# A change to a kernel

A Trainium2 kernel in Tile. Each change is traced through the code before it is run; then its result is given, and at the end why.

## The inputs

The reference program's inputs, by name, type and shape:

~~~text
L0_attn_x: float32 [1, 8192, 512]
L0_attn_W_in: float32 [512, 1536]
L0_attn_b_in: float32 [1536]
L0_attn_short_w: float32 [1536, 3]
L0_attn_short_b: float32 [1536]
L0_attn_W1: float32 [3, 64]
L0_attn_b1: float32 [64]
L0_attn_f1: float32 [64]
L0_attn_W2: float32 [64, 64]
L0_attn_b2: float32 [64]
L0_attn_f2: float32 [64]
L0_attn_W3: float32 [64, 512]
L0_attn_b3: float32 [512]
L0_attn_filter_bias: float32 [512]
L0_attn_W_out: float32 [512, 512]
L0_attn_b_out: float32 [512]
L0_ffn_controller: float32 [512, 32, 4]
L0_ffn_f1: float32 [512, 32, 4, 32]
L0_ffn_bias: float32 [32, 4, 32]
L0_ffn_f2: float32 [32, 4, 32, 512]
~~~

## The kernel

This version passes the check below.

~~~python
import math
from contextlib import ExitStack
import numpy as np
import concourse.bacc as bacc
import concourse.bass as bass
import concourse.tile as tile
from concourse import mybir
from concourse._compat import with_exitstack
from concourse.bass_utils import run_bass_kernel_spmd
from concourse.masks import make_identity
F32 = mybir.dt.float32
AF = mybir.ActivationFunctionType
ALU = mybir.AluOpType
AX = mybir.AxisListType
P = 128
L, D = 8192, 512
HID = 64
E, S, F = 32, 4, 32
ES = E * S
T = E
NCT = D // P
N1, N2 = 128, 64
TB = 512
NTB = L // TB
BT = 1024
NT = BT // P
NG = BT // T
NBLK = L // BT
EQ = 8
EPS = 1e-5
C1 = 6.28125
C2 = float(np.float32(np.floor((2 * math.pi - C1) * 2**22) / 2**22))
C3 = float(np.float32(2 * math.pi - C1 - C2))
ROUND = 1.5 * 2.0**23
PI = float(np.nextafter(np.float32(math.pi), np.float32(0)))
def shape_constants():
    k1, n1 = np.arange(N1) + 0.25, np.arange(N1)
    k2, n2 = np.arange(N2), np.arange(N2)
    a = 2 * np.pi * np.outer(n1, k1) / N1
    c_in = np.stack([np.cos(a), np.sin(a)], 1)
    t = 2 * np.pi * n2[:, None, None] * (k1[None, :, None] + N1 * k2[None, None, :]) / L
    co, si = np.cos(t), np.sin(t)
    c_mid = np.concatenate([np.stack([co, si], 2), np.stack([-si, co], 2)], 0)
    b = 2 * np.pi * np.outer(k2, n2) / N2
    co, si = np.cos(b), np.sin(b)
    c_back = np.stack([np.stack([co, -si], 1), np.stack([si, co], 1)], 1)
    c_back = np.tile(c_back, (2, 1, 1, 1))
    f = 2 * np.pi * k1[:, None, None] * (N2 * n1[None, None, :] + n2[None, :, None]) / L
    c_out = np.stack([np.cos(f), np.sin(f)], 2) / L
    pos = np.arange(L, dtype=np.float32)
    time = pos / np.float32(L - 1)
    phase = np.float32(0.0001) * (np.float32(2.0 * math.pi) * pos / np.float32(L))
    pe = np.stack([time, np.cos(phase), -np.sin(phase)], 0)
    pe = pe[:, ::-1].reshape(3, N1, N2).transpose(0, 2, 1)
    pe = pe.reshape(3, 2, L // 2).transpose(1, 0, 2).reshape(6, L // 2)
    negt = -time[::-1].reshape(N1, N2)
    dmax, dmin = math.log(0.01) / 0.3, math.log(0.01) / 1.5
    delta = np.abs(np.linspace(dmax, dmin, D))
    mask = np.kron(np.eye(S), np.ones((F, NG)))
    consts = {
        "c_in": c_in,
        "c_mid": c_mid,
        "c_back": c_back,
        "c_out": c_out,
        "pe": pe,
        "negt": negt,
        "delta": np.tile(delta, (P, 1)),
        "tie": np.tile(np.linspace(0.0, 1e-6, T), (P, 1)),
        "emask": np.tile(mask[:, None, :], (1, 4, 1)),
        "gmask": np.kron(np.eye(P // T), np.ones((T, 1))),
    }
    return {k: np.ascontiguousarray(v, dtype=np.float32) for k, v in consts.items()}
@with_exitstack
def hyena_then_experts(ctx: ExitStack, tc: tile.TileContext, i: dict, out: bass.AP):
    nc = tc.nc
    const = ctx.enter_context(tc.tile_pool(name="const", bufs=1))
    dram = ctx.enter_context(tc.tile_pool(name="dram", bufs=1, space=bass.MemoryType.DRAM))
    def load(pool, name):
        t = pool.tile(list(i[name].shape), F32, tag=name, name=name + "_sb")
        nc.sync.dma_start(out=t, in_=i[name])
        return t
    ident = const.tile([P, P], F32, tag="ident", name="ident")
    make_identity(nc, ident)
    def in_dram(what, shape):
        return [dram.tile(shape, F32, tag=f"{what}{ct}", name=f"{what}{ct}") for ct in range(NCT)]
    y_dram = in_dram("y", [P, L])
    with tc.tile_pool(name="psum1", bufs=8, space=bass.MemoryType.PSUM) as psum:
        def bank(name):
            return psum.tile([P, 512], F32, tag="ps", name=name)
        between = in_dram("x0", [P, L]), in_dram("gate", [P, L]), in_dram("taps", [P, P, N2])
        project(tc, i, bank, load, between)
    with tc.tile_pool(name="psum2", bufs=4, space=bass.MemoryType.PSUM) as psum:
        def banks(name):
            return psum.tile([P, 1024], F32, tag="ps", name=name)
        convolve(tc, i, banks, load, between, y_dram)
    with tc.tile_pool(name="psum3", bufs=8, space=bass.MemoryType.PSUM) as psum:
        def bank(name):
            return psum.tile([P, 512], F32, tag="ps", name=name)
        experts(tc, i, bank, load, ident, y_dram, out)
def project(tc, i, bank, load, between):
    nc = tc.nc
    x0_dram, gate_dram, taps_dram = between
    with tc.tile_pool(name="pr1", bufs=1) as hp, tc.tile_pool(name="pr2", bufs=2) as wk:
        win = hp.tile([P, NCT, 3 * D], F32, tag="win", name="win")
        pe = load(hp, "pe")
        w1 = load(hp, "W1p")
        w2 = load(hp, "W2p")
        bf = load(hp, "bf")
        chan = load(hp, "chan")
        for k in range(NCT):
            nc.sync.dma_start(out=win[:, k, :], in_=i["W_in"][k * P : (k + 1) * P, :])
        w3 = load(hp, "W3p")
        b3 = load(hp, "b3b")
        negt = load(hp, "negt")
        delta = load(hp, "delta")
        h2 = hp.tile([P, L // 2], F32, tag="h2", name="h2")
        carry = hp.tile([P, NCT, 3, 2], F32, tag="carry", name="carry")
        nc.gpsimd.memset(carry, 0.0)
        def sine(dst, ps, layer, name):
            a = wk.tile([P, 512], F32, tag="a", name="a" + name)
            n = wk.tile([P, 512], F32, tag="n", name="n" + name)
            b_ap, f_ap = bf[:, 2 * layer : 2 * layer + 1], bf[:, 2 * layer + 1 : 2 * layer + 2]
            nc.vector.tensor_scalar(a, ps, b_ap, f_ap, ALU.add, ALU.mult)
            nc.vector.tensor_scalar(n, a, 1.0 / (2 * math.pi), ROUND, ALU.mult, ALU.add)
            nc.vector.tensor_scalar(n, n, ROUND, None, ALU.subtract)
            for c in (C1, C2, C3):
                nc.vector.scalar_tensor_tensor(a, n, -c, a, ALU.mult, ALU.add)
            nc.vector.tensor_scalar(a, a, PI, -PI, ALU.min, ALU.max)
            nc.scalar.activation(dst, a, AF.Sin)
        h1s = {}
        def filter_1(j):
            ps = bank(f"pf1_{j}")
            nc.tensor.matmul(ps, w1, pe[:, bass.ts(j, 512)], start=True, stop=True)
            h1s[j] = wk.tile([P, 512], F32, tag="h1", name=f"h1_{j}")
            sine(h1s[j], ps, 0, f"0_{j}")
        def filter_2(j):
            ps = bank(f"pf2_{j}")
            nc.tensor.matmul(ps, w2, h1s.pop(j), start=True, stop=True)
            sine(h2[:, bass.ts(j, 512)], ps, 1, f"1_{j}")
        taps = {}
        def some_taps(ct, j):
            chans = bass.ts(ct, P)
            if j == 0:
                taps[ct] = wk.tile([P, P, N2], F32, tag="taps", name=f"taps_{ct}", bufs=1)
            ps = bank(f"pk_{ct}_{j}")
            ex = wk.tile([P, 4, P], F32, tag="ex", name=f"ex_{ct}_{j}")
            kb = wk.tile([P, 4, P], F32, tag="kb", name=f"kb_{ct}_{j}")
            for q in range(4):
                n2 = 4 * j + q
                half, col = n2 // (N2 // 2), n2 % (N2 // 2)
                nc.tensor.matmul(
                    ps[:, q * P : (q + 1) * P], h2[:, bass.ts(col, P)], w3[:, half, chans],
                    start=True, stop=True,
                )
                nc.scalar.activation(
                    ex[:, q, :], delta[:, chans], AF.Exp, scale=negt[:, n2 : n2 + 1]
                )
            nc.vector.tensor_tensor(
                kb, ps.rearrange("p (q c) -> p q c", q=4),
                b3[:, None, chans].to_broadcast([P, 4, P]), ALU.add,
            )
            nc.gpsimd.tensor_tensor(
                taps[ct][:, :, 4 * j : 4 * j + 4].rearrange("p c q -> p q c"), kb, ex, ALU.mult
            )
            if j == N2 // 4 - 1:
                nc.sync.dma_start(out=taps_dram[ct], in_=taps.pop(ct))
        def projection(b, ct):
            toks = slice(b * TB, (b + 1) * TB)
            u = wk.tile([P, 3, TB + 2], F32, tag="u", name=f"u_{ct}_{b}")
            nc.gpsimd.tensor_copy(u[:, :, 0:2], carry[:, ct])
            got = []
            for s in range(3):
                def ch(what):
                    at = (s * NCT + ct) * 5 + what
                    return chan[:, at : at + 1]
                ps = bank(f"pu_{ct}_{b}_{s}")
                cols = slice(s * D + ct * P, s * D + (ct + 1) * P)
                for k in range(NCT):
                    nc.tensor.matmul(
                        ps, win[:, k, cols], xt[:, k, :], start=(k == 0), stop=(k == NCT - 1)
                    )
                nc.scalar.activation(u[:, s, 2:], ps, AF.Identity, bias=ch(0))
                o = wk.tile([P, TB], F32, tag=f"o{s}", name=f"o{s}_{ct}_{b}")
                nc.scalar.activation(o, u[:, s, 2:], AF.Identity, bias=ch(1), scale=ch(4))
                for w in (1, 0):
                    nc.vector.scalar_tensor_tensor(
                        o, u[:, s, w : w + TB], ch(2 + w), o, ALU.mult, ALU.add
                    )
                got.append(o)
            nc.gpsimd.tensor_copy(carry[:, ct], u[:, :, TB : TB + 2])
            gate = wk.tile([P, TB], F32, tag="gate", name=f"gate_{ct}_{b}")
            nc.gpsimd.tensor_tensor(gate, got[2], got[1], ALU.mult)
            nc.sync.dma_start(out=x0_dram[ct][:, toks], in_=got[0])
            nc.sync.dma_start(out=gate_dram[ct][:, toks], in_=gate)
        rides = []
        nf = L // 2 // 512
        for j in range(nf):
            rides += [(filter_1, j)]
            if j:
                rides += [(filter_2, j - 1)]
        rides += [(filter_2, nf - 1)]
        rides += [(some_taps, ct, j) for ct in range(NCT) for j in range(N2 // 4)]
        slots = NTB * NCT
        done = 0
        for b in range(NTB):
            xt = wk.tile([P, NCT, TB], F32, tag="xt", name=f"xt_{b}")
            nc.sync.dma_start(
                out=xt, in_=i["xT"][:, b * TB : (b + 1) * TB].rearrange("(k p) t -> p k t", p=P)
            )
            for ct in range(NCT):
                projection(b, ct)
                upto = len(rides) * (b * NCT + ct + 1) // slots
                for f, *args in rides[done:upto]:
                    f(*args)
                done = upto
CC = 8
KC = 4
def convolve(tc, i, banks, load, between, y_dram):
    nc = tc.nc
    x0_dram, gate_dram, taps_dram = between
    with tc.tile_pool(name="cv1", bufs=1) as hp, tc.tile_pool(name="cv2", bufs=2) as wk:
        cin = load(hp, "c_in")
        cback = load(hp, "c_back")
        chan = load(hp, "chan")
        for ct in range(NCT):
            a = hp.tile([P, 2, N1, P], F32, tag="a", name=f"a_{ct}")
            x0 = hp.tile([P, L], F32, tag="x0", name=f"x0_{ct}")
            nc.sync.dma_start(out=x0, in_=x0_dram[ct])
            for c0 in range(0, P, CC):
                vk = wk.tile([P, 2, CC, N2], F32, tag="vk", name=f"vk_{ct}_{c0}", bufs=3)
                nc.sync.dma_start(
                    out=vk[:, 0],
                    in_=gate_dram[ct][c0 : c0 + CC, :].rearrange("c (a b) -> a c b", b=N2),
                )
                nc.sync.dma_start(out=vk[:, 1], in_=taps_dram[ct][:, c0 : c0 + CC, :])
                for src in (1, 0):
                    ps = banks(f"pa_{ct}_{c0}_{src}")
                    for c in range(CC):
                        for r in range(2):
                            nc.tensor.matmul(
                                ps[r * 64 : (r + 1) * 64, c * N1 : (c + 1) * N1],
                                vk[:, src, c, :], cin[:, r, :], start=True, stop=True,
                            )
                    o = a[:, src, :, c0 : c0 + CC]
                    v = ps.rearrange("p (c k) -> p k c", c=CC)
                    if src:
                        nc.scalar.copy(o, v)
                    else:
                        nc.vector.tensor_copy(o, v)
            spec = a[:, 1].rearrange("p k (r c) -> p k r c", r=2)
            for g in range(N1 // KC):
                if g % 2 == 0:
                    tab = wk.tile([P, 2 * KC, P], F32, tag="tab", name=f"tab_{ct}_{g}")
                    nc.sync.dma_start(out=tab, in_=i["c_mid"][:, g * KC : (g + 2) * KC, :, :].rearrange("p k r c -> p k (r c)"))
                nm = f"_{ct}_{g}"
                ps = banks("px" + nm).rearrange("p (j s r c) -> p j s r c", j=KC, s=2, r=2)
                for j in range(KC):
                    for r in range(2):
                        for h in range(2):
                            nc.tensor.matmul(
                                ps[h * 64 : (h + 1) * 64, j, :, r, :],
                                tab[:, g % 2 * KC + j, r * 64 : (r + 1) * 64],
                                a[:, :, g * KC + j, h * 64 : (h + 1) * 64],
                                start=True, stop=True,
                            )
                hs = wk.tile([P, KC, 2, 64], F32, tag="hs", name="hs" + nm)
                nc.scalar.copy(hs, ps[:, :, 1])
                t = [wk.tile([P, KC, 2, 64], F32, tag=f"t{r}", name=f"t{r}{nm}") for r in range(2)]
                for r in range(2):
                    nc.vector.tensor_tensor(
                        t[r], ps[:, :, 0], hs[:, :, r : r + 1, :].to_broadcast([P, KC, 2, 64]), ALU.mult
                    )
                o = spec[:, g * KC : (g + 1) * KC]
                nc.gpsimd.tensor_tensor(o[:, :, 0], t[0][:, :, 0], t[1][:, :, 1], ALU.subtract)
                nc.gpsimd.tensor_tensor(o[:, :, 1], t[0][:, :, 1], t[1][:, :, 0], ALU.add)
            z = a[:, 0].rearrange("p k c -> p (k c)").rearrange("p (n c) -> p n c", c=P)
            for c0 in range(0, 64, CC // 2):
                ps = banks(f"pz_{ct}_{c0}").rearrange("p (h c n) -> p h c n", h=2, c=CC // 2)
                for c in range(CC // 2):
                    for r in range(2):
                        for h in range(2):
                            rows = slice(h * 64, (h + 1) * 64)
                            nc.tensor.matmul(
                                ps[:, h, c, :], spec[rows, :, r, c0 + c], cback[rows, r].rearrange("p q n -> p (q n)"),
                                start=(r == 0), stop=(r == 1),
                            )
                for h in range(2):
                    o = z[:, :, h * 64 + c0 : h * 64 + c0 + CC // 2]
                    v = ps[:, h].rearrange("p c n -> p n c")
                    if h:
                        nc.scalar.copy(o, v)
                    else:
                        nc.vector.tensor_copy(o, v)
            x0v = x0.rearrange("p (a b) -> p a b", b=N2)
            fb = chan[:, 12 * 5 + ct : 12 * 5 + ct + 1]
            for n0 in range(0, N2, 4):
                tab = wk.tile([P, 4, 2, N1], F32, tag="tabo", name=f"tabo_{ct}_{n0}", bufs=3)
                nc.sync.dma_start(out=tab, in_=i["c_out"][:, n0 : n0 + 4])
                if n0 % 8 == 0:
                    ps = banks(f"py_{ct}_{n0}").rearrange("p (q a) -> p q a", q=8)
                for q in range(4):
                    for r in range(2):
                        nc.tensor.matmul(
                            ps[:, n0 % 8 + q, :], z[:, r * N2 + n0 + q, :], tab[:, q, r, :],
                            start=(r == 0), stop=(r == 1),
                        )
                if n0 % 8:
                    o = x0v[:, :, n0 - 4 : n0 + 4]
                    nc.vector.scalar_tensor_tensor(
                        o, ps.rearrange("p q a -> p a q"), fb, o, ALU.add, ALU.mult
                    )
            nc.sync.dma_start(out=y_dram[ct], in_=x0)
def experts(tc, i, bank, load, ident, y_dram, out):
    nc = tc.nc
    with tc.tile_pool(name="ex1", bufs=1) as cp, tc.tile_pool(name="ex2", bufs=2) as wk, tc.tile_pool(
        name="ex3", bufs=3
    ) as w3, tc.tile_pool(name="exd", bufs=2, space=bass.MemoryType.DRAM) as dp:
        wout = cp.tile([P, NCT, D], F32, tag="wout", name="wout")
        nc.sync.dma_start(out=wout, in_=i["W_out"].rearrange("(k p) d -> p k d", p=P))
        ctrl = cp.tile([P, NCT, ES], F32, tag="ctrl", name="ctrl")
        nc.sync.dma_start(out=ctrl, in_=i["ctrl"].rearrange("(k p) e -> p k e", p=P))
        bout = load(cp, "b_outb")
        tie = load(cp, "tie")
        emask = load(cp, "emask")
        gmask = load(cp, "gmask")
        ebias = load(cp, "ebias")
        def rstd_of(var, n, name):
            ve = wk.tile([P, n], F32, tag="ve", name="ve" + name)
            r = wk.tile([P, n], F32, tag="rs", name="rs" + name)
            t = wk.tile([P, n], F32, tag="rt", name="rt" + name)
            nc.vector.tensor_scalar(ve, var, EPS, None, ALU.add)
            nc.scalar.activation(t, ve, AF.Sqrt)
            nc.vector.reciprocal(r, t)
            nc.vector.tensor_tensor(t, r, r, ALU.mult)
            nc.vector.tensor_tensor(t, t, ve, ALU.mult)
            nc.vector.tensor_scalar(t, t, -0.5, 1.5, ALU.mult, ALU.add)
            nc.vector.tensor_tensor(r, r, t, ALU.mult)
            return r
        def stats(src, mv, name):
            st = wk.tile([P, nc.vector.BN_STATS_DIM], F32, tag="st", name="st" + name)
            nc.vector.bn_stats(st, src)
            nc.vector.bn_aggr(mv, st)
        def front(blk):
            t0 = blk * BT
            x1 = wk.tile([P, NT, D], F32, tag="x1", name=f"x1_{blk}")
            permT = wk.tile([P, BT], F32, tag="permT", name=f"permT_{blk}")
            perm = wk.tile([P, NT, ES], F32, tag="perm", name=f"perm_{blk}")
            for hb in range(2):
                nm = f"_{blk}_{hb}"
                mv = wk.tile([P, 4, 2], F32, tag="mv", name="mv" + nm)
                for q in range(4):
                    t = 4 * hb + q
                    rows = slice(t0 + t * P, t0 + (t + 1) * P)
                    yt = w3.tile([P, NCT, P], F32, tag="yt", name=f"yt{nm}_{q}")
                    for ct in range(NCT):
                        nc.sync.dma_start(out=yt[:, ct, :], in_=y_dram[ct][:, rows])
                    xt = w3.tile([P, D], F32, tag="xt", name=f"xt{nm}_{q}")
                    nc.sync.dma_start(out=xt, in_=i["x"][rows, :])
                    nc.gpsimd.tensor_tensor(xt, xt, bout, ALU.add)
                    ps = bank(f"po{nm}_{q}")
                    for ct in range(NCT):
                        nc.tensor.matmul(
                            ps, yt[:, ct, :], wout[:, ct, :], start=(ct == 0), stop=(ct == NCT - 1)
                        )
                    nc.vector.tensor_tensor(x1[:, t, :], ps, xt, ALU.add)
                    stats(x1[:, t, :], mv[:, q, :], f"1{nm}_{q}")
                rs = rstd_of(mv[:, :, 1], 4, "1" + nm)
                x1T = wk.tile([P, NCT, 512], F32, tag="x1T", name="x1T" + nm, bufs=1)
                for q in range(4):
                    t = 4 * hb + q
                    nc.vector.tensor_scalar(
                        x1[:, t, :], x1[:, t, :], mv[:, q, 0:1], rs[:, q : q + 1],
                        ALU.subtract, ALU.mult,
                    )
                    ps = bank(f"pxT{nm}_{q}")
                    for k in range(NCT):
                        nc.tensor.transpose(
                            ps[:, k * P : (k + 1) * P], x1[:, t, k * P : (k + 1) * P], ident
                        )
                    nc.scalar.copy(
                        x1T[:, :, q * P : (q + 1) * P], ps.rearrange("p (k t) -> p k t", k=NCT)
                    )
                ps = bank("pl" + nm)
                for k in range(NCT):
                    nc.tensor.matmul(
                        ps, ctrl[:, k, :], x1T[:, k, :], start=(k == 0), stop=(k == NCT - 1)
                    )
                lg = wk.tile([P, 16, T], F32, tag="lg", name="lg" + nm)
                nc.vector.tensor_tensor(
                    lg, ps.rearrange("p (g t) -> p g t", t=T),
                    tie[:, None, :].to_broadcast([P, 16, T]), ALU.add,
                )
                mx = wk.tile([P, 16], F32, tag="mx", name="mx" + nm)
                nc.vector.tensor_reduce(mx, lg, AX.X, ALU.max)
                half = permT[:, hb * 512 : (hb + 1) * 512]
                nc.vector.tensor_tensor(
                    half.rearrange("p (g t) -> p g t", t=T), lg,
                    mx[:, :, None].to_broadcast([P, 16, T]), ALU.is_equal,
                )
                ps = bank("pp" + nm)
                for q in range(4):
                    nc.tensor.transpose(
                        ps[:, q * P : (q + 1) * P], half[:, q * P : (q + 1) * P], ident
                    )
                nc.scalar.copy(
                    perm[:, 4 * hb : 4 * hb + 4, :].rearrange("p q e -> p (q e)"), ps
                )
            return x1, permT, perm
        def middle(blk, x1, perm):
            inter = dp.tile([E, S * NG, D], F32, tag="inter", name=f"inter_{blk}")
            def dispatch(eq):
                nm = f"_{blk}_{eq}"
                bd = wk.tile([P, NT, EQ * S, 4], F32, tag="bd", name="bd" + nm)
                nc.gpsimd.tensor_tensor(
                    bd,
                    perm[:, :, eq * EQ * S : (eq + 1) * EQ * S, None].to_broadcast([P, NT, EQ * S, 4]),
                    gmask[:, None, None, :].to_broadcast([P, NT, EQ * S, 4]), ALU.mult,
                )
                dT = wk.tile([P, NCT, EQ * S, NG], F32, tag="dT", name="dT" + nm)
                for k in range(NCT):
                    for hb in range(2):
                        ps = bank(f"pd{nm}_{k}_{hb}")
                        for q in range(4):
                            t = 4 * hb + q
                            nc.tensor.matmul(
                                ps[:, q * P : (q + 1) * P], x1[:, t, k * P : (k + 1) * P],
                                bd[:, t].rearrange("p e g -> p (e g)"), start=True, stop=True,
                            )
                        nc.scalar.copy(
                            dT[:, k, :, hb * 16 : (hb + 1) * 16].rearrange(
                                "p e (q g) -> p q e g", q=4
                            ),
                            ps.rearrange("p (q e g) -> p q e g", q=4, g=4),
                        )
                return dT
            def inner(e0, dT):
                nm, eh = f"_{blk}_{e0}", e0 % EQ
                f1 = wk.tile([P, NCT, 4 * P], F32, tag="f1", name="f1" + nm)
                nc.sync.dma_start(
                    out=f1, in_=i["f1"][:, e0 * P : (e0 + 4) * P].rearrange("(k p) c -> p k c", p=P)
                )
                ps = bank("ph" + nm)
                for e in range(4):
                    es = (eh + e) * S
                    for k in range(NCT):
                        nc.tensor.matmul(
                            ps[:, e * P : (e + 1) * P], f1[:, k, e * P : (e + 1) * P],
                            dT[:, k, es : es + S, :].rearrange("p e g -> p (e g)"),
                            start=(k == 0), stop=(k == NCT - 1),
                        )
                hb = wk.tile([P, 4, P], F32, tag="hb", name="hb" + nm)
                nc.vector.tensor_tensor(
                    hb, ps.rearrange("p (e c) -> p e c", e=4),
                    ebias[:, e0 : e0 + 4, None].to_broadcast([P, 4, P]), ALU.add,
                )
                h = wk.tile([P, 4, P], F32, tag="h", name="h" + nm)
                nc.vector.scalar_tensor_tensor(h, hb, 0.0, emask, ALU.max, ALU.mult)
                return h
            def outer(e0, h):
                nm = f"_{blk}_{e0}"
                f2 = wk.tile([P, 4, D], F32, tag="f2", name="f2" + nm)
                nc.sync.dma_start(
                    out=f2, in_=i["f2"][e0 * P : (e0 + 4) * P, :].rearrange("(e p) d -> p e d", p=P)
                )
                for e in range(4):
                    ps = bank(f"pi{nm}_{e}")
                    nc.tensor.matmul(ps, h[:, e, :], f2[:, e, :], start=True, stop=True)
                    st = w3.tile([P, D], F32, tag="stage", name=f"stage{nm}_{e}")
                    if e % 2:
                        nc.vector.tensor_copy(st, ps)
                    else:
                        nc.scalar.copy(st, ps)
                    nc.sync.dma_start(out=inter[e0 + e], in_=st)
            dT = dispatch(0)
            h = None
            for eq in range(E // EQ):
                now = dT
                for e0 in range(eq * EQ, (eq + 1) * EQ, 4):
                    next_h = inner(e0, now)
                    if h is not None:
                        outer(e0 - 4, h)
                    h = next_h
                    if e0 % EQ == 0 and eq + 1 < E // EQ:
                        dT = dispatch(eq + 1)
            outer(E - 4, h)
            return inter
        def back(blk, x1, permT, inter):
            t0 = blk * BT
            mv = wk.tile([P, NT, 2], F32, tag="mv2", name=f"mv2_{blk}")
            z = wk.tile([P, NT, D], F32, tag="z", name=f"z_{blk}", bufs=1)
            inter_v = inter.rearrange("e (s g) d -> (e s) g d", s=S)
            for t in range(NT):
                it = wk.tile([P, 4, D], F32, tag="it", name=f"it_{blk}_{t}")
                nc.sync.dma_start(out=it, in_=inter_v[:, 4 * t : 4 * t + 4, :])
                ps = bank(f"pc_{blk}_{t}")
                for g in range(4):
                    tok = (4 * t + g) * T
                    nc.tensor.matmul(
                        ps[g * T : (g + 1) * T, :], permT[:, tok : tok + T], it[:, g, :],
                        start=True, stop=True,
                    )
                nc.vector.tensor_tensor(z[:, t, :], ps, x1[:, t, :], ALU.add)
                stats(z[:, t, :], mv[:, t, :], f"2_{blk}_{t}")
            rs = rstd_of(mv[:, :, 1], NT, f"2_{blk}")
            for t in range(NT):
                nc.vector.tensor_scalar(
                    z[:, t, :], z[:, t, :], mv[:, t, 0:1], rs[:, t : t + 1], ALU.subtract, ALU.mult
                )
                nc.sync.dma_start(out=out[t0 + t * P : t0 + (t + 1) * P, :], in_=z[:, t, :])
        x1, permT, perm = front(0)
        for blk in range(NBLK):
            inter = middle(blk, x1, perm)
            ahead = front(blk + 1) if blk + 1 < NBLK else None
            back(blk, x1, permT, inter)
            if ahead is not None:
                x1, permT, perm = ahead
def laid_out(a):
    a = {k: np.asarray(v) for k, v in a.items()}
    g = {k[len("L0_attn_") :]: v for k, v in a.items() if k.startswith("L0_attn_")}
    m = {k[len("L0_ffn_") :]: v for k, v in a.items() if k.startswith("L0_ffn_")}
    def by_channel(v):
        return v.reshape(3 * NCT, P).T
    w1 = np.zeros((6, P), np.float32)
    w2 = np.zeros((P, P), np.float32)
    w3 = np.zeros((P, 2, D), np.float32)
    for h in range(2):
        at = slice(h * HID, (h + 1) * HID)
        w1[3 * h : 3 * h + 3, at] = g["W1"]
        w2[at, at] = g["W2"]
        w3[at, h] = g["W3"]
    chan = np.stack(
        [by_channel(g["b_in"]), by_channel(g["short_b"])]
        + [by_channel(g["short_w"][:, k]) for k in range(3)],
        -1,
    ).reshape(P, 60)
    return {
        "x": g["x"].reshape(L, D),
        "xT": g["x"].reshape(L, D).T,
        "W_in": g["W_in"],
        "chan": np.concatenate([chan, g["filter_bias"].reshape(NCT, P).T], 1),
        "W1p": w1,
        "W2p": w2,
        "W3p": w3,
        "bf": np.stack([np.tile(g[k], 2) for k in ("b1", "f1", "b2", "f2")], 1),
        "b3b": np.tile(g["b3"], (P, 1)),
        "W_out": g["W_out"],
        "b_outb": np.tile(g["b_out"], (P, 1)),
        "ctrl": m["controller"].reshape(D, ES),
        "f1": m["f1"].reshape(D, ES * F),
        "f2": m["f2"].reshape(ES * F, D),
        "ebias": m["bias"].reshape(E, S * F).T,
    }
def kernel(**inputs):
    nc = bacc.Bacc("TRN2", target_bir_lowering=False, num_devices=1)
    arrays, args = {}, {}
    for name, v in {**laid_out(inputs), **shape_constants()}.items():
        v = np.ascontiguousarray(v)
        arrays[f"in_{name}"] = v
        args[name] = nc.dram_tensor(
            f"in_{name}", v.shape, mybir.dt.from_np(v.dtype), kind="ExternalInput"
        ).ap()
    out = nc.dram_tensor("out_0", (L, D), F32, kind="ExternalOutput").ap()
    with tile.TileContext(nc) as tc:
        hyena_then_experts(tc, args, out)
    r = run_bass_kernel_spmd(nc, [arrays], core_ids=[0])
    return r.results[0]["out_0"].reshape(1, L, D)
~~~

## The check

Each version is built for the chip and then run in the instruction-level simulator with its race detector on. The run must end, and the outputs must be finite and agree with the reference within bounds. A version can fail by a data race, a semaphore race, a deadlock, NaN or inf, wrong values, a read of memory that it has not written, or a refusal by the build. The simulator fills memory that was never written with NaN and refuses most reads of bytes that still belong to an earlier tile. Tile gives a tile its slot at its first write; tiles of one tag take their slots in the order in which the code first writes them, while other ready work may be reordered; a deadlock over slots is found when the kernel is built.

## Change 1, to the kernel above

~~~diff
--- before.py
+++ after.py
@@ -22,11 +22,12 @@
 N1, N2 = 128, 64
 TB = 512
 NTB = L // TB
-BT = 1024
-NT = BT // P
+BT = 2048
+HT = BT // P // 2
 NG = BT // T
 NBLK = L // BT
-EQ = 8
+R = 4
+EQ = E // R
 EPS = 1e-5
 C1 = 6.28125
 C2 = float(np.float32(np.floor((2 * math.pi - C1) * 2**22) / 2**22))
@@ -56,7 +57,6 @@
     negt = -time[::-1].reshape(N1, N2)
     dmax, dmin = math.log(0.01) / 0.3, math.log(0.01) / 1.5
     delta = np.abs(np.linspace(dmax, dmin, D))
-    mask = np.kron(np.eye(S), np.ones((F, NG)))
     consts = {
         "c_in": c_in,
         "c_mid": c_mid,
@@ -66,8 +66,6 @@
         "negt": negt,
         "delta": np.tile(delta, (P, 1)),
         "tie": np.tile(np.linspace(0.0, 1e-6, T), (P, 1)),
-        "emask": np.tile(mask[:, None, :], (1, 4, 1)),
-        "gmask": np.kron(np.eye(P // T), np.ones((T, 1))),
     }
     return {k: np.ascontiguousarray(v, dtype=np.float32) for k, v in consts.items()}
 @with_exitstack
@@ -93,10 +91,7 @@
         def banks(name):
             return psum.tile([P, 1024], F32, tag="ps", name=name)
         convolve(tc, i, banks, load, between, y_dram)
-    with tc.tile_pool(name="psum3", bufs=8, space=bass.MemoryType.PSUM) as psum:
-        def bank(name):
-            return psum.tile([P, 512], F32, tag="ps", name=name)
-        experts(tc, i, bank, load, ident, y_dram, out)
+    experts(tc, i, load, ident, y_dram, out)
 def project(tc, i, bank, load, between):
     nc = tc.nc
     x0_dram, gate_dram, taps_dram = between
@@ -310,20 +305,22 @@
                         o, ps.rearrange("p q a -> p a q"), fb, o, ALU.add, ALU.mult
                     )
             nc.sync.dma_start(out=y_dram[ct], in_=x0)
-def experts(tc, i, bank, load, ident, y_dram, out):
+def experts(tc, i, load, ident, y_dram, out):
     nc = tc.nc
     with tc.tile_pool(name="ex1", bufs=1) as cp, tc.tile_pool(name="ex2", bufs=2) as wk, tc.tile_pool(
-        name="ex3", bufs=3
-    ) as w3, tc.tile_pool(name="exd", bufs=2, space=bass.MemoryType.DRAM) as dp:
+        name="pair", bufs=3, space=bass.MemoryType.PSUM
+    ) as pp2, tc.tile_pool(name="single", bufs=2, space=bass.MemoryType.PSUM) as pp1:
         wout = cp.tile([P, NCT, D], F32, tag="wout", name="wout")
         nc.sync.dma_start(out=wout, in_=i["W_out"].rearrange("(k p) d -> p k d", p=P))
         ctrl = cp.tile([P, NCT, ES], F32, tag="ctrl", name="ctrl")
         nc.sync.dma_start(out=ctrl, in_=i["ctrl"].rearrange("(k p) e -> p k e", p=P))
         bout = load(cp, "b_outb")
         tie = load(cp, "tie")
-        emask = load(cp, "emask")
-        gmask = load(cp, "gmask")
         ebias = load(cp, "ebias")
+        def bank(name):
+            return pp1.tile([P, 512], F32, tag="ps", name=name)
+        def pair(name):
+            return pp2.tile([P, 1024], F32, tag="pp", name=name)
         def rstd_of(var, n, name):
             ve = wk.tile([P, n], F32, tag="ve", name="ve" + name)
             r = wk.tile([P, n], F32, tag="rs", name="rs" + name)
@@ -340,52 +337,64 @@
             st = wk.tile([P, nc.vector.BN_STATS_DIM], F32, tag="st", name="st" + name)
             nc.vector.bn_stats(st, src)
             nc.vector.bn_aggr(mv, st)
-        def front(blk):
-            t0 = blk * BT
-            x1 = wk.tile([P, NT, D], F32, tag="x1", name=f"x1_{blk}")
-            permT = wk.tile([P, BT], F32, tag="permT", name=f"permT_{blk}")
-            perm = wk.tile([P, NT, ES], F32, tag="perm", name=f"perm_{blk}")
-            for hb in range(2):
-                nm = f"_{blk}_{hb}"
-                mv = wk.tile([P, 4, 2], F32, tag="mv", name="mv" + nm)
-                for q in range(4):
-                    t = 4 * hb + q
-                    rows = slice(t0 + t * P, t0 + (t + 1) * P)
-                    yt = w3.tile([P, NCT, P], F32, tag="yt", name=f"yt{nm}_{q}")
+        class Block:
+            pass
+        def front(b, u):
+            t0 = b.first + u * HT * P
+            x1 = b.x1[u] = wk.tile([P, HT, D], F32, tag="x1", name=f"x1_{b.n}_{u}", bufs=3)
+            permT = b.permT[u] = wk.tile([P, HT * P], F32, tag="permT", name=f"permT_{b.n}_{u}", bufs=3)
+            if u == 0:
+                b.perm = wk.tile([P, 2 * HT, ES], F32, tag="perm", name=f"perm_{b.n}", bufs=1)
+            mvs = {}
+            def project(hb, q):
+                nm = f"_{b.n}_{u}_{hb}_{q}"
+                t = 4 * hb + q
+                rows = slice(t0 + t * P, t0 + (t + 1) * P)
+                if q == 0:
+                    mvs[hb] = wk.tile([P, 4, 2], F32, tag="mv", name=f"mv_{b.n}_{u}_{hb}")
+                if q % 2 == 0:
+                    b.yt = wk.tile([P, NCT, 2 * P], F32, tag="yt", name="yt" + nm)
                     for ct in range(NCT):
-                        nc.sync.dma_start(out=yt[:, ct, :], in_=y_dram[ct][:, rows])
-                    xt = w3.tile([P, D], F32, tag="xt", name=f"xt{nm}_{q}")
-                    nc.sync.dma_start(out=xt, in_=i["x"][rows, :])
-                    nc.gpsimd.tensor_tensor(xt, xt, bout, ALU.add)
-                    ps = bank(f"po{nm}_{q}")
-                    for ct in range(NCT):
-                        nc.tensor.matmul(
-                            ps, yt[:, ct, :], wout[:, ct, :], start=(ct == 0), stop=(ct == NCT - 1)
+                        nc.sync.dma_start(
+                            out=b.yt[:, ct, :], in_=y_dram[ct][:, rows.start : rows.start + 2 * P]
                         )
-                    nc.vector.tensor_tensor(x1[:, t, :], ps, xt, ALU.add)
-                    stats(x1[:, t, :], mv[:, q, :], f"1{nm}_{q}")
-                rs = rstd_of(mv[:, :, 1], 4, "1" + nm)
-                x1T = wk.tile([P, NCT, 512], F32, tag="x1T", name="x1T" + nm, bufs=1)
-                for q in range(4):
-                    t = 4 * hb + q
-                    nc.vector.tensor_scalar(
-                        x1[:, t, :], x1[:, t, :], mv[:, q, 0:1], rs[:, q : q + 1],
-                        ALU.subtract, ALU.mult,
-                    )
-                    ps = bank(f"pxT{nm}_{q}")
-                    for k in range(NCT):
-                        nc.tensor.transpose(
-                            ps[:, k * P : (k + 1) * P], x1[:, t, k * P : (k + 1) * P], ident
-                        )
-                    nc.scalar.copy(
-                        x1T[:, :, q * P : (q + 1) * P], ps.rearrange("p (k t) -> p k t", k=NCT)
-                    )
+                xt = wk.tile([P, D], F32, tag="xt", name="xt" + nm)
+                nc.sync.dma_start(out=xt, in_=i["x"][rows, :])
+                nc.gpsimd.tensor_tensor(xt, xt, bout, ALU.add)
+                ps = bank("po" + nm)
+                for ct in range(NCT):
+                    nc.tensor.matmul(
+                        ps, b.yt[:, ct, q % 2 * P : (q % 2 + 1) * P], wout[:, ct, :],
+                        start=(ct == 0), stop=(ct == NCT - 1),
+                    )
+                nc.vector.tensor_tensor(x1[:, t, :], ps, xt, ALU.add)
+                stats(x1[:, t, :], mvs[hb][:, q, :], "1" + nm)
+            def norm(hb, q):
+                nm = f"_{b.n}_{u}_{hb}_{q}"
+                t = 4 * hb + q
+                if q == 0:
+                    b.rs = rstd_of(mvs[hb][:, :, 1], 4, "1" + nm)
+                    b.x1T = wk.tile([P, NCT, 512], F32, tag="x1T", name="x1T" + nm, bufs=1)
+                nc.vector.tensor_scalar(
+                    x1[:, t, :], x1[:, t, :], mvs[hb][:, q, 0:1], b.rs[:, q : q + 1],
+                    ALU.subtract, ALU.mult,
+                )
+                ps = bank("pxT" + nm)
+                for k in range(NCT):
+                    nc.tensor.transpose(
+                        ps[:, k * P : (k + 1) * P], x1[:, t, k * P : (k + 1) * P], ident
+                    )
+                nc.scalar.copy(
+                    b.x1T[:, :, q * P : (q + 1) * P], ps.rearrange("p (k t) -> p k t", k=NCT)
+                )
+            def choose(hb):
+                nm = f"_{b.n}_{u}_{hb}"
                 ps = bank("pl" + nm)
                 for k in range(NCT):
                     nc.tensor.matmul(
-                        ps, ctrl[:, k, :], x1T[:, k, :], start=(k == 0), stop=(k == NCT - 1)
-                    )
-                lg = wk.tile([P, 16, T], F32, tag="lg", name="lg" + nm)
+                        ps, ctrl[:, k, :], b.x1T[:, k, :], start=(k == 0), stop=(k == NCT - 1)
+                    )
+                lg = wk.tile([P, 16, T], F32, tag="lg", name="lg" + nm, bufs=1)
                 nc.vector.tensor_tensor(
                     lg, ps.rearrange("p (g t) -> p g t", t=T),
                     tie[:, None, :].to_broadcast([P, 16, T]), ALU.add,
@@ -397,123 +406,176 @@
                     half.rearrange("p (g t) -> p g t", t=T), lg,
                     mx[:, :, None].to_broadcast([P, 16, T]), ALU.is_equal,
                 )
-                ps = bank("pp" + nm)
+            def turn(hb):
+                ps = bank(f"pp_{b.n}_{u}_{hb}")
                 for q in range(4):
-                    nc.tensor.transpose(
-                        ps[:, q * P : (q + 1) * P], half[:, q * P : (q + 1) * P], ident
-                    )
+                    at = hb * 512 + q * P
+                    nc.tensor.transpose(ps[:, q * P : (q + 1) * P], permT[:, at : at + P], ident)
                 nc.scalar.copy(
-                    perm[:, 4 * hb : 4 * hb + 4, :].rearrange("p q e -> p (q e)"), ps
-                )
-            return x1, permT, perm
-        def middle(blk, x1, perm):
-            inter = dp.tile([E, S * NG, D], F32, tag="inter", name=f"inter_{blk}")
-            def dispatch(eq):
-                nm = f"_{blk}_{eq}"
-                bd = wk.tile([P, NT, EQ * S, 4], F32, tag="bd", name="bd" + nm)
-                nc.gpsimd.tensor_tensor(
-                    bd,
-                    perm[:, :, eq * EQ * S : (eq + 1) * EQ * S, None].to_broadcast([P, NT, EQ * S, 4]),
-                    gmask[:, None, None, :].to_broadcast([P, NT, EQ * S, 4]), ALU.mult,
-                )
-                dT = wk.tile([P, NCT, EQ * S, NG], F32, tag="dT", name="dT" + nm)
-                for k in range(NCT):
-                    for hb in range(2):
-                        ps = bank(f"pd{nm}_{k}_{hb}")
-                        for q in range(4):
-                            t = 4 * hb + q
-                            nc.tensor.matmul(
-                                ps[:, q * P : (q + 1) * P], x1[:, t, k * P : (k + 1) * P],
-                                bd[:, t].rearrange("p e g -> p (e g)"), start=True, stop=True,
-                            )
-                        nc.scalar.copy(
-                            dT[:, k, :, hb * 16 : (hb + 1) * 16].rearrange(
-                                "p e (q g) -> p q e g", q=4
-                            ),
-                            ps.rearrange("p (q e g) -> p q e g", q=4, g=4),
+                    b.perm[:, u * HT + 4 * hb : u * HT + 4 * hb + 4, :].rearrange("p q e -> p (q e)"),
+                    ps,
+                )
+            def after(piece):
+                yield piece
+            for q in range(4):
+                yield project(0, q)
+            for q in range(4):
+                yield project(1, q)
+                yield norm(0, q)
+            yield choose(0)
+            yield norm(1, 0)
+            yield turn(0)
+            for q in range(1, 4):
+                yield norm(1, q)
+            yield choose(1)
+            yield turn(1)
+        def dispatch(b, k):
+            dT = wk.tile([P, ES, NG], F32, tag="big", name=f"dT_{b.n}_{k}")
+            for tq in range(4):
+                u, hb = tq // 2, tq % 2
+                pss = [pair(f"pd_{b.n}_{k}_{tq}_{jj}") for jj in range(2)]
+                for q in range(4):
+                    t = 4 * hb + q
+                    for j in range(4):
+                        rows = slice(j * T, (j + 1) * T)
+                        nc.tensor.matmul(
+                            pss[j // 2][:, j % 2 * 512 + q * P : j % 2 * 512 + (q + 1) * P],
+                            b.x1[u][rows, t, k * P : (k + 1) * P], b.perm[rows, u * HT + t, :],
+                            start=True, stop=True,
                         )
-                return dT
-            def inner(e0, dT):
-                nm, eh = f"_{blk}_{e0}", e0 % EQ
-                f1 = wk.tile([P, NCT, 4 * P], F32, tag="f1", name="f1" + nm)
-                nc.sync.dma_start(
-                    out=f1, in_=i["f1"][:, e0 * P : (e0 + 4) * P].rearrange("(k p) c -> p k c", p=P)
-                )
-                ps = bank("ph" + nm)
-                for e in range(4):
-                    es = (eh + e) * S
-                    for k in range(NCT):
-                        nc.tensor.matmul(
-                            ps[:, e * P : (e + 1) * P], f1[:, k, e * P : (e + 1) * P],
-                            dT[:, k, es : es + S, :].rearrange("p e g -> p (e g)"),
-                            start=(k == 0), stop=(k == NCT - 1),
-                        )
-                hb = wk.tile([P, 4, P], F32, tag="hb", name="hb" + nm)
-                nc.vector.tensor_tensor(
-                    hb, ps.rearrange("p (e c) -> p e c", e=4),
-                    ebias[:, e0 : e0 + 4, None].to_broadcast([P, 4, P]), ALU.add,
-                )
-                h = wk.tile([P, 4, P], F32, tag="h", name="h" + nm)
-                nc.vector.scalar_tensor_tensor(h, hb, 0.0, emask, ALU.max, ALU.mult)
-                return h
-            def outer(e0, h):
-                nm = f"_{blk}_{e0}"
-                f2 = wk.tile([P, 4, D], F32, tag="f2", name="f2" + nm)
-                nc.sync.dma_start(
-                    out=f2, in_=i["f2"][e0 * P : (e0 + 4) * P, :].rearrange("(e p) d -> p e d", p=P)
-                )
-                for e in range(4):
-                    ps = bank(f"pi{nm}_{e}")
-                    nc.tensor.matmul(ps, h[:, e, :], f2[:, e, :], start=True, stop=True)
-                    st = w3.tile([P, D], F32, tag="stage", name=f"stage{nm}_{e}")
-                    if e % 2:
-                        nc.vector.tensor_copy(st, ps)
+                for jj in range(2):
+                    o = dT.rearrange("p c (u j t) -> p u j c t", u=2, j=4)[
+                        :, u, 2 * jj : 2 * jj + 2, :, 4 * hb : 4 * hb + 4
+                    ]
+                    ps = pss[jj].rearrange("p (j q c) -> p j c q", j=2, q=4)
+                    if jj:
+                        nc.vector.tensor_copy(o, ps)
                     else:
-                        nc.scalar.copy(st, ps)
-                    nc.sync.dma_start(out=inter[e0 + e], in_=st)
-            dT = dispatch(0)
-            h = None
-            for eq in range(E // EQ):
-                now = dT
-                for e0 in range(eq * EQ, (eq + 1) * EQ, 4):
-                    next_h = inner(e0, now)
-                    if h is not None:
-                        outer(e0 - 4, h)
-                    h = next_h
-                    if e0 % EQ == 0 and eq + 1 < E // EQ:
-                        dT = dispatch(eq + 1)
-            outer(E - 4, h)
-            return inter
-        def back(blk, x1, permT, inter):
-            t0 = blk * BT
-            mv = wk.tile([P, NT, 2], F32, tag="mv2", name=f"mv2_{blk}")
-            z = wk.tile([P, NT, D], F32, tag="z", name=f"z_{blk}", bufs=1)
-            inter_v = inter.rearrange("e (s g) d -> (e s) g d", s=S)
-            for t in range(NT):
-                it = wk.tile([P, 4, D], F32, tag="it", name=f"it_{blk}_{t}")
-                nc.sync.dma_start(out=it, in_=inter_v[:, 4 * t : 4 * t + 4, :])
-                ps = bank(f"pc_{blk}_{t}")
-                for g in range(4):
-                    tok = (4 * t + g) * T
+                        nc.scalar.copy(o, ps)
+            return dT
+        def inner(b, k, dT):
+            if k == 0:
+                b.h = wk.tile([P, EQ, S, NG], F32, tag="h", name=f"h_{b.n}", bufs=1)
+            for half in range(2):
+                ps = pair(f"ph_{b.n}_{k}_{half}").rearrange("p (q s g) -> p q s g", q=4, s=S)
+                for two in range(2):
+                    at = 4 * half + 2 * two
+                    f1 = wk.tile([P, 2, S, R, F], F32, tag="f1", name=f"f1_{b.n}_{k}_{at}")
+                    nc.sync.dma_start(
+                        out=f1.rearrange("p q s r f -> p (q s r f)"),
+                        in_=i["f1"][k * P : (k + 1) * P, at * ES * R : (at + 2) * ES * R],
+                    )
+                    for q in range(2):
+                        for s in range(S):
+                            for r in range(R):
+                                nc.tensor.matmul(
+                                    ps[r * F : (r + 1) * F, 2 * two + q, s, :], f1[:, q, s, r, :],
+                                    dT[:, s * E + r * EQ + at + q, :], start=True, stop=True,
+                                )
+                h = b.h[:, 4 * half : 4 * half + 4]
+                if k == 0:
+                    nc.vector.tensor_tensor(
+                        h, ps,
+                        ebias[:, 4 * half * S : 4 * (half + 1) * S]
+                        .rearrange("p (q s) -> p q s", s=S)[:, :, :, None]
+                        .to_broadcast([P, 4, S, NG]),
+                        ALU.add,
+                    )
+                else:
+                    nc.vector.tensor_tensor(h, ps, h, ALU.add)
+                if k == NCT - 1:
+                    nc.vector.tensor_scalar(h, h, 0.0, None, ALU.max)
+        def outer(b, u, c):
+            big = wk.tile([P, 2, P, T], F32, tag="big", name=f"si_{b.n}_{u}_{c}")
+            stage = big[:, 0]
+            for half in range(2):
+                pss = [pair(f"pi_{b.n}_{u}_{c}_{half}_{rr}") for rr in range(2)]
+                for two in range(2):
+                    at = 4 * half + 2 * two
+                    f2 = wk.tile([P, 2, S, P], F32, tag="f2", name=f"f2_{b.n}_{u}_{c}_{at}", bufs=4)
+                    nc.sync.dma_start(
+                        out=f2.rearrange("p q s d -> p (q s d)"), in_=i["f2"][c, at // 2]
+                    )
+                    for q in range(2):
+                        for s in range(S):
+                            for r in range(R):
+                                rows = slice(r * F, (r + 1) * F)
+                                col = r % 2 * 512 + (2 * two + q) * P
+                                nc.tensor.matmul(
+                                    pss[r // 2][s * T : (s + 1) * T, col : col + P],
+                                    b.h[rows, at + q, s, u * T : (u + 1) * T], f2[rows, q, s, :],
+                                    start=True, stop=True,
+                                )
+                for rr in range(2):
+                    o = stage.rearrange("p d (r q) -> p r d q", r=R)[
+                        :, 2 * rr : 2 * rr + 2, :, 4 * half : 4 * half + 4
+                    ]
+                    nc.scalar.copy(o, pss[rr].rearrange("p (r q d) -> p r d q", r=2, q=4))
+            for dh in range(2):
+                d = slice(dh * 64, (dh + 1) * 64)
+                nc.vector.transpose(
+                    big[:, 1, d].rearrange("p d g -> p (d g)"), stage[:, d].rearrange("p d e -> p (d e)")
+                )
+            return big[:, 1]
+        def back(b, u, c, it):
+            ps = pair(f"pc_{b.n}_{u}_{c}").rearrange("p (t d) -> p t d", t=HT)
+            for t in range(HT):
+                for j in range(4):
+                    tok = (4 * t + j) * T
                     nc.tensor.matmul(
-                        ps[g * T : (g + 1) * T, :], permT[:, tok : tok + T], it[:, g, :],
-                        start=True, stop=True,
-                    )
-                nc.vector.tensor_tensor(z[:, t, :], ps, x1[:, t, :], ALU.add)
-                stats(z[:, t, :], mv[:, t, :], f"2_{blk}_{t}")
-            rs = rstd_of(mv[:, :, 1], NT, f"2_{blk}")
-            for t in range(NT):
-                nc.vector.tensor_scalar(
-                    z[:, t, :], z[:, t, :], mv[:, t, 0:1], rs[:, t : t + 1], ALU.subtract, ALU.mult
+                        ps[j * T : (j + 1) * T, t, :], b.permT[u][:, tok : tok + T],
+                        it[:, :, j * HT + t], start=True, stop=True,
+                    )
+            x1 = b.x1[u][:, :, c * P : (c + 1) * P]
+            nc.vector.tensor_tensor(x1, ps, x1, ALU.add)
+            if c < NCT - 1:
+                return
+            t0 = b.first + u * HT * P
+            z = b.x1[u]
+            mv = wk.tile([P, HT, 2], F32, tag="mv2", name=f"mv2_{b.n}_{u}")
+            for t in range(HT):
+                stats(z[:, t, :], mv[:, t, :], f"2_{b.n}_{u}_{t}")
+            rs = rstd_of(mv[:, :, 1], HT, f"2_{b.n}_{u}")
+            nm = wk.tile([P, HT], F32, tag="nm", name=f"nm_{b.n}_{u}")
+            nc.vector.tensor_tensor(nm, mv[:, :, 0], rs, ALU.mult)
+            nc.vector.tensor_scalar(nm, nm, -1.0, None, ALU.mult)
+            for t in range(HT):
+                nc.scalar.activation(
+                    z[:, t, :], z[:, t, :], AF.Identity, bias=nm[:, t : t + 1], scale=rs[:, t : t + 1]
                 )
                 nc.sync.dma_start(out=out[t0 + t * P : t0 + (t + 1) * P, :], in_=z[:, t, :])
-        x1, permT, perm = front(0)
-        for blk in range(NBLK):
-            inter = middle(blk, x1, perm)
-            ahead = front(blk + 1) if blk + 1 < NBLK else None
-            back(blk, x1, permT, inter)
-            if ahead is not None:
-                x1, permT, perm = ahead
+        def some(pieces, n):
+            for _ in range(n):
+                next(pieces, None)
+        blocks = []
+        for n in range(NBLK):
+            b = Block()
+            b.n, b.first, b.x1, b.permT = n, n * BT, {}, {}
+            blocks.append(b)
+        for u in range(2):
+            some(front(blocks[0], u), 99)
+        last = None
+        for b in blocks:
+            ahead = blocks[b.n + 1] if b.n + 1 < NBLK else None
+            dT = dispatch(b, 0)
+            if last:
+                back(*last)
+                last = None
+            for k in range(NCT):
+                ready, dT = dT, dispatch(b, k + 1) if k < NCT - 1 else None
+                inner(b, k, ready)
+            for u in range(2):
+                pieces = front(ahead, u) if ahead else iter(())
+                some(pieces, 2 - 2 * u)
+                for c in range(NCT):
+                    it = outer(b, u, c)
+                    some(pieces, 0 if u and c == 0 else 3)
+                    if last:
+                        back(*last)
+                    last = (b, u, c, it)
+                    some(pieces, 5 if u and c == 0 else 2)
+                some(pieces, 99)
+        back(*last)
 def laid_out(a):
     a = {k: np.asarray(v) for k, v in a.items()}
     g = {k[len("L0_attn_") :]: v for k, v in a.items() if k.startswith("L0_attn_")}
@@ -545,10 +607,11 @@
         "b3b": np.tile(g["b3"], (P, 1)),
         "W_out": g["W_out"],
         "b_outb": np.tile(g["b_out"], (P, 1)),
-        "ctrl": m["controller"].reshape(D, ES),
-        "f1": m["f1"].reshape(D, ES * F),
-        "f2": m["f2"].reshape(ES * F, D),
-        "ebias": m["bias"].reshape(E, S * F).T,
+        "ctrl": m["controller"].transpose(0, 2, 1).reshape(D, ES),
+        "f1": m["f1"].reshape(D, R, EQ, S, F).transpose(0, 2, 3, 1, 4).reshape(D, ES * F),
+        "f2": m["f2"].reshape(R, EQ // 2, 2, S, F, NCT, P).transpose(5, 1, 0, 4, 2, 3, 6)
+        .reshape(NCT, EQ // 2, P, 2 * S * P),
+        "ebias": m["bias"].reshape(R, EQ, S, F).transpose(0, 3, 1, 2).reshape(P, EQ * S),
     }
 def kernel(**inputs):
     nc = bacc.Bacc("TRN2", target_bir_lowering=False, num_devices=1)
~~~

### Trace

1. Hunks in order.
 - Constants: `BT = 2048`, `HT = 8`, `NG = 64`, `NBLK = 4`, `R = 4`, `EQ = 8`; `NT` goes.
 - `mask`, `emask`, `gmask` go.
 - PSUM: `psum3` goes; pools `pair` (3 tiles of [P,1024]) and `single` (2 of [P,512]) come.
 - Pools `w3` and `dp` (DRAM `inter`) go.
 - `front` becomes a generator with pieces `project`, `norm`, `choose`, `turn`.
 - `dispatch` uses 32-row matmuls instead of `bd`. `inner` accumulates over k in SBUF `b.h`. `outer` ends in `nc.vector.transpose`. `back` adds per channel block.
 - New driver loop; tag `big` is shared by `dT` and `si`.
 - `laid_out`: `ctrl`, `f1`, `f2`, `ebias` are reordered.

2. Dangling names. Are `NT`, `emask`, `gmask`, `w3` or `dp` still read? Every reader of them stood in removed lines. `half` in `choose` is the retained context line over `permT`, which is bound in the closure. `load(cp, "ebias")` now gives [128, 32].

3. PSUM space: 3 × 2 banks + 2 × 1 bank = 8 banks. It fits exactly, and the earlier PSUM pools are closed.

4. SBUF per partition, KiB. `wk`: x1 16×3=48, permT 4×3=12, perm 8, yt 4×2=8, xt 2×2=4, x1T 8, lg 2, big 32×2=64, h 8, f1 4×2=8, f2 4×4=16, in all 186. `cp`: wout 8, ctrl 2, bout 2, tie and ebias 0.25. ident is 0.5. The sum is 198.75, and the small tags (ve, rs, rt, st, mv, mx, mv2, nm) add under 1. The Trainium skill's SBUF page leaves about 208, so the margin exceeds 5.

5. Layout of the front. `ctrl` columns become s*32+e, so `permT` partitions are s*32+e. `turn` transposes 128 tokens into `b.perm[:, u*8+4*hb+q, :]`. For u=1, hb=1, q=3 the index is 15 of 16. `yt` is loaded at q=0 and 2 with 256 tokens; q=1 and 3 read the second half through `b.yt`. Rows at t=7 end at t0+1024. The piece order puts `project(1, 0)` before `norm(0, 0)`, and each norm reads `mvs[hb]` after its four `stats`. `mv` has two slots, enough for hb 0 and 1.

6. Does a later `x1T` or `rs` displace a live one? `choose(0)` reads `x1T` before `norm(1, 0)` allocates the next. Between `norm(0,0)` and `norm(0,3)` at most one final `back` allocates `rs`, and two slots hold both. No holder needs a later allocation to release it.

7. `dispatch`, k=0, tq=0: for j the rows are 32j..32j+31, K=32, M=128, N=128. Output is `pss[j // 2]` at column j%2*512+q*128. Could two row tiles meet in one bank, which the Trainium skill's PSUM page says collides even between TensorE writes? j=0 uses pair 0 bank 0, j=1 pair 0 bank 1, j=2 pair 1 bank 0, j=3 pair 1 bank 1. Each row tile has its own bank, closed by `j // 2` and `j % 2 * 512`. On slot reuse the copy stands between. tq=3 gives u=1, hb=1, t=7, perm index 15. Both operands start at the same partition, and 96 is an allowed row tile.

8. Evacuation: destination `p u j c t` sliced [P,2,128,4]; source `p j c q` is [P,2,128,4]. Group column is u*32+j*8+t, so all 64 columns are written over four tq and two jj. DVE and ACT read different pair tiles, hence different banks. Three free dims are used on each side.

9. `inner`: `f1` columns at*512..(at+2)*512 equal 1024 elements, matching [2,4,4,32]; the last is 6*512..4096. Host order is (EQ,S,R,F), the tile order. rhs `dT[:, s*32+r*8+at+q, :]` is [128,64]; at most 96+24+7=127. Output goes to partitions 32r, index 2*two+q, s: 4·4·64=1024 columns. `start=True` clears bits only; every region has one matmul, so no partial sum is lost. The k sum is in SBUF: k=0 writes h = ps + bias, k=1..3 add, and k=3 applies ReLU. `ebias` is (R,F) by (EQ,S), columns 16*half..+16, right for [P,4,4,64]. Only one PSUM input per DVE instruction.

10. `outer`: host `f2` is (NCT, 4, R·F, 2·S·P); `[c, at // 2]` takes 0..3. lhsT `b.h[32r.., at+q, s, 32u..]` is [32,32], rhs is [32,128], output partitions 32s. Bank is pair r//2, half r%2: a bank per row tile again. Column 2*two+q at most 3 stays within 512. The stage receives [P, d, e=r*8+q]; halves and rr cover all 32 e before the transpose.

11. Transpose: does the blockwise form give what `back` reads? The Vector page says 32×32 blocks are transposed independently. Block (s, d) holds g by e and becomes e by g, so `it[(s e), d, g]` with g=j*8+t. `back` reads `it[:, :, j * HT + t]` and `permT` tokens (4t+j)*32, contracting over s*32+e. The orders agree. Input and output are separate halves of `big`. Whether the builder takes a [128, 2048] fp32 transpose is not printed; the skill's rule that both dims divide by 32 is met.

12. `back`: ps [P,8,128], written at quadrants j; all 32 regions are filled. `x1` is added in place after all four dispatches of the block. At c=3 all four channel blocks are summed, then statistics, and bias −mean·rs with scale rs equals the old normalisation.

13. Slots of `big` (2). Block b: D0 needs the slot of si(b−1,1,2), whose `back` was issued at c=3. `back(*last)` then frees si(b−1,1,3) for D1. D2 follows `inner(b,0)`, D3 follows `inner(b,1)`. si0 takes D2's slot, si1 D3's, and si2 comes after back of si0. `ready, dT = dT, dispatch(...)` parses as a pair, with None only at k=3. No cycle.

14. Slots of `x1` (3). In block b: b0 and b1 live, ahead0 takes the one of (b−1,1), freed by the `back` after `dispatch(b, 0)`. For ahead1, u=1 starts `some(pieces, 0)`, again 0 at c=0, then `back(b,0,3)` with the output DMA, then 5 pieces. The first write follows the last read. `permT` runs the same way and is written later still. `perm` has one slot: ahead's `turn(0)` follows `dispatch(b, 3)`. `h` has one: the next k=0 write follows `outer(b,1,3)`.

15. Piece counts: 4+8+1+1+1+3+1+1=20. u=0 draws 2+4·5=22; u=1 draws 5·4=20; `some(pieces, 99)` drains. Last block: `iter(())` gives nothing, and the last `back(*last)` closes unit 1. `pair` tiles: at most two are held at once of three, and none spans a piece.

16. Weighing: no fault was found. The riskiest accesses are the row-tiled PSUM writes, closed by `j // 2`/`r // 2` with `% 2 * 512`, and `x1` of ahead1, closed by `some(pieces, 0 if u and c == 0 else 3)` before `back`. The remaining doubt is the builder's view of the wide fp32 transpose. The forecast is that the check will be passed.

Verdict before the run: it passes the check (chance of passing: 88 in 100).

### Result

The version passed the check. It also gave the right result on a Trainium2 chip.

## Why change 1 passed

A near version deadlocked:

~~~text
DeadlockException: Deadlock detected!
Tile f1_1_0_4_14958 (needed by I-14959, InstDMACopy from kernel.py::464) is waiting for a slot of tag 'f1' of pool 'ex2' (bufs=2); all of that tag's slots are held by f1_1_0_0_14888, f1_1_0_2_14922.
Tile xt_1_1_0_2_13812 (needed by I-13813, InstDMACopy from kernel.py::362) is waiting for a slot of tag 'xt' of pool 'ex2' (bufs=2); all of that tag's slots are held by xt_1_1_0_0_13636, xt_1_1_0_1_13648.
Tile x1_1_1_13628 (needed by I-13644, InstTensorTensor from kernel.py::370) is waiting for a slot of tag 'x1' of pool 'ex2' (bufs=3); all of that tag's slots are held by x1_0_0_11359, x1_0_1_11590, x1_1_0_12707.
[cut]
~~~

From that version to this one:

~~~diff
--- before.py
+++ after.py
@@ -567,12 +567,12 @@
             for u in range(2):
                 pieces = front(ahead, u) if ahead else iter(())
-                some(pieces, 2)
+                some(pieces, 2 - 2 * u)
                 for c in range(NCT):
                     it = outer(b, u, c)
-                    some(pieces, 3)
+                    some(pieces, 0 if u and c == 0 else 3)
                     if last:
                         back(*last)
                     last = (b, u, c, it)
-                    some(pieces, 2)
+                    some(pieces, 5 if u and c == 0 else 2)
                 some(pieces, 99)
         back(*last)
~~~

The easiest place to break is tag `x1`, with `bufs=3`. While block b finishes, its two units and unit 0 of the next block fill the three slots. Unit 1 of the next block therefore takes the slot of unit 0 of block b, which `back(b, 0, 3)` still updates, normalises and sends out. That `back` is issued in the pass u=1, c=0. The passing code draws no piece before it: `2 - 2 * u` gives 0, and `0 if u and c == 0 else 3` gives 0. The five pieces come afterwards.

The near version drew 2 + 3 = 5 pieces first. Its message matches: `x1_1_1_13628` waits while `x1_0_0`, `x1_0_1` and `x1_1_0` hold all slots, and `xt_1_1_0_2` waits behind two earlier `xt` tiles.

The closing edge is not in the printed part of the message. A likely one is tag `st`: `stats` in `project` comes before `stats` in `back` in code order. The first needs the slot of `x1_0_0`, and the second is needed to free it. The deciding rule, from the check's description, is that tiles of one tag are first written in code order. The `f1` wait is a further symptom, and its link is cut.

The trace in hindsight. The forecast was right. Step 14 decided it: it named the slot of `x1` that unit 1 of the next block needs and put `back(b,0,3)` before the first write, which is exactly what the near version broke. It did not follow tags such as `st`, through which the wait probably closes into a cycle. Recounting gives 198.75 KiB for the large tiles, 8 PSUM banks, 20 pieces, and draws of 22 and 20. The result settles the doubt left open in steps 11 and 16: the builder accepts the [128, 2048] fp32 transpose, and its result is right on the chip.

To carry over. When generator pieces are interleaved with a consumer, find the piece that first writes a tile into a full tag, and check that the last use of the tile whose slot it takes is issued earlier. Check also that no shared tag, such as a statistics scratch, is first written by the blocked piece before that last use needs it.
